# Spreading the one-time setup (layer-1 attention terms, rotary tables, mask and expert rows) over later steps of the first batch, with new scratch homes and filler matmuls that keep the PE clock up

A Trainium2 kernel in raw Bass, reviewed for correctness before it was run.

## The reference

~~~python
import numpy as np
import jax
import jax.numpy as jnp
def _softmax(x, axis=-1):
    return jax.nn.softmax(x, axis=axis)
def _gelu(x):
    return jax.nn.gelu(x, approximate=True)
def _silu(x):
    return jax.nn.silu(x)
def _sigmoid(x):
    return jax.nn.sigmoid(x)
def _layernorm(x, axis=-1, eps=1e-05):
    m = jnp.mean(x, axis=axis, keepdims=True)
    v = jnp.var(x, axis=axis, keepdims=True)
    return (x - m) / jnp.sqrt(v + eps)
def _scatter_add(tgt, idx, src, axis=0):
    return tgt.at[idx].add(src)
def _segment_sum(src, seg, n):
    return jax.ops.segment_sum(src, seg, n)
kernel_name = 'mk_xattn_ffn_d1_seqx_r8_9eff33'
def setup_inputs(seed: int=0):
    np.random.seed(seed)
    _w = jnp.asarray
    def _rec_inputs():
        import jax
        import jax.numpy as jnp
        _rk = jax.random.key(seed)
        x = 0.01048 + 0.1018 * jax.random.normal(jax.random.fold_in(_rk, 1), (4, 256, 256), jnp.float32)
        _lenS = 256 - jax.random.randint(jax.random.fold_in(_rk, 7), (4,), 0, max(1, 256 // 4) + 1, jnp.int32)
        _lenS2 = 256 - jax.random.randint(jax.random.fold_in(_rk, 8), (4,), 0, max(1, 256 // 4) + 1, jnp.int32)
        _ctx_512P = jax.random.normal(jax.random.fold_in(_rk, 11), (4, 16, 64), jnp.float32)
        _ctx_512c = jax.random.dirichlet(jax.random.fold_in(_rk, 511), 0.3 * jnp.ones((16,), jnp.float32), (4, 256))
        _ctx_512t = jnp.einsum('bsk,bkd->bsd', _ctx_512c, _ctx_512P)
        _ctx_512t = _ctx_512t * jax.lax.rsqrt(jnp.mean(jnp.square(_ctx_512t)) + 1e-12) * 0.953939
        ctx_512 = -0.000292821 + 1.00034 * (_ctx_512t + 0.3 * jax.random.normal(jax.random.fold_in(_rk, 611), (4, 256, 64), jnp.float32))
        return (x, ctx_512)
    x, ctx_512 = _rec_inputs()
    def _L0_xattn_setup():
        import jax, jax.numpy as jnp
        import numpy as np
        LRELU_ALPHA = 0.2
        MASK_VAL = -10000000000.0
        B, N, F_IN = (4, 256, 64)
        H, F_OUT = (8, 32)
        F_HID = H * F_OUT
        def gat_layer(x, adj, W, a_self, a_neigh, b):
            feat = jnp.einsum('nf,hfo->hno', x, W)
            attn_self = jnp.einsum('hno,ho->hn', feat, a_self)
            attn_neigh = jnp.einsum('hno,ho->hn', feat, a_neigh)
            e = attn_self[:, :, None] + attn_neigh[:, None, :]
            e = jax.nn.leaky_relu(e, LRELU_ALPHA)
            e = e + MASK_VAL * (1.0 - adj)[None, :, :]
            alpha = jax.nn.softmax(e, axis=-1)
            out = jnp.einsum('hnm,hmo->hno', alpha, feat) + b[:, None, :]
            out = jnp.transpose(out, (1, 0, 2)).reshape(out.shape[1], -1)
            return jax.nn.elu(out)
        key = jax.random.key(seed)
        ks = jax.random.split(key, 10)
        feats = jax.random.normal(ks[0], (B, N, F_IN), dtype=jnp.float32)
        a = (jax.random.uniform(ks[1], (B, N, N)) < 0.01).astype(jnp.float32)
        adj = jnp.maximum(a, jnp.eye(N, dtype=jnp.float32)[None])
        s0 = 1.0 / np.sqrt(F_IN)
        s1 = 1.0 / np.sqrt(F_HID)
        return {'feats': feats, 'adj': adj, 'W0': jax.random.normal(ks[2], (H, F_IN, F_OUT), dtype=jnp.float32) * s0, 'a_self0': jax.random.normal(ks[3], (H, F_OUT), dtype=jnp.float32) * 0.1, 'a_neigh0': jax.random.normal(ks[4], (H, F_OUT), dtype=jnp.float32) * 0.1, 'b0': jnp.zeros((H, F_OUT), dtype=jnp.float32), 'W1': jax.random.normal(ks[5], (H, F_HID, F_OUT), dtype=jnp.float32) * s1, 'a_self1': jax.random.normal(ks[6], (H, F_OUT), dtype=jnp.float32) * 0.1, 'a_neigh1': jax.random.normal(ks[7], (H, F_OUT), dtype=jnp.float32) * 0.1, 'b1': jnp.zeros((H, F_OUT), dtype=jnp.float32)}
    _L0_xattn_all = _L0_xattn_setup()
    _L0_xattn_in = {k: v for k, v in _L0_xattn_all.items() if k in ('W0', 'a_self0', 'a_neigh0', 'b0', 'W1', 'a_self1', 'a_neigh1', 'b1')}
    del _L0_xattn_all
    def _L0_ffn_setup():
        import jax, jax.numpy as jnp
        import numpy as np
        ROPE_THETA = 1000000.0
        TOP_K = 2
        def rmsnorm(x, w, eps=1e-06):
            xf = x.astype(jnp.float32)
            n = jax.lax.rsqrt(jnp.mean(xf * xf, axis=-1, keepdims=True) + eps)
            return (xf * n).astype(x.dtype) * w
        def rope_tables(seq_len, head_dim):
            freqs = 1.0 / ROPE_THETA ** (jnp.arange(0, head_dim, 2, dtype=jnp.float32) / head_dim)
            t = jnp.arange(seq_len, dtype=jnp.float32)
            f = jnp.outer(t, freqs)
            return (jnp.cos(f), jnp.sin(f))
        def apply_rope(x, cos, sin):
            half = x.shape[-1] // 2
            x1, x2 = (x[..., :half], x[..., half:])
            c = cos[None, None]
            s = sin[None, None]
            return jnp.concatenate([x1 * c - x2 * s, x2 * c + x1 * s], axis=-1)
        key = jax.random.key(seed)
        ks = jax.random.split(key, 8)
        B, S, D = (2, 256, 256)
        Hq, Hkv, hd = (16, 4, 128)
        E, I = (8, 176)
        sc = 0.02
        return {'hidden': jax.random.normal(ks[0], (B, S, D), jnp.float32), 'attn_norm_w': jnp.ones((D,), jnp.float32), 'q_w': jax.random.normal(ks[1], (Hq * hd, D), jnp.float32) * sc, 'k_w': jax.random.normal(ks[2], (Hkv * hd, D), jnp.float32) * sc, 'v_w': jax.random.normal(ks[3], (Hkv * hd, D), jnp.float32) * sc, 'o_w': jax.random.normal(ks[4], (D, Hq * hd), jnp.float32) * sc, 'q_norm_w': jnp.ones((hd,), jnp.float32), 'k_norm_w': jnp.ones((hd,), jnp.float32), 'ffn_norm_w': jnp.ones((D,), jnp.float32), 'gate_w': jax.random.normal(ks[5], (E, D), jnp.float32) * sc, 'wg': jax.random.normal(ks[6], (E, I, D), jnp.float32) * sc, 'wu': jax.random.normal(ks[7], (E, I, D), jnp.float32) * sc, 'wd': jax.random.normal(jax.random.fold_in(key, 99), (E, D, I), jnp.float32) * sc}
    _L0_ffn_all = _L0_ffn_setup()
    _L0_ffn_in = {k: v for k, v in _L0_ffn_all.items() if k in ('attn_norm_w', 'q_w', 'k_w', 'v_w', 'o_w', 'q_norm_w', 'k_norm_w', 'ffn_norm_w', 'gate_w', 'wg', 'wu', 'wd')}
    del _L0_ffn_all
    return {'x': x, 'ctx_512': ctx_512, 'L0_xattn_W0': _L0_xattn_in['W0'], 'L0_xattn_a_self0': _L0_xattn_in['a_self0'], 'L0_xattn_a_neigh0': _L0_xattn_in['a_neigh0'], 'L0_xattn_b0': _L0_xattn_in['b0'], 'L0_xattn_W1': _L0_xattn_in['W1'], 'L0_xattn_a_self1': _L0_xattn_in['a_self1'], 'L0_xattn_a_neigh1': _L0_xattn_in['a_neigh1'], 'L0_xattn_b1': _L0_xattn_in['b1'], 'L0_ffn_attn_norm_w': _L0_ffn_in['attn_norm_w'], 'L0_ffn_q_w': _L0_ffn_in['q_w'], 'L0_ffn_k_w': _L0_ffn_in['k_w'], 'L0_ffn_v_w': _L0_ffn_in['v_w'], 'L0_ffn_o_w': _L0_ffn_in['o_w'], 'L0_ffn_q_norm_w': _L0_ffn_in['q_norm_w'], 'L0_ffn_k_norm_w': _L0_ffn_in['k_norm_w'], 'L0_ffn_ffn_norm_w': _L0_ffn_in['ffn_norm_w'], 'L0_ffn_gate_w': _L0_ffn_in['gate_w'], 'L0_ffn_wg': _L0_ffn_in['wg'], 'L0_ffn_wu': _L0_ffn_in['wu'], 'L0_ffn_wd': _L0_ffn_in['wd']}
def reference(x, ctx_512, L0_xattn_W0, L0_xattn_a_self0, L0_xattn_a_neigh0, L0_xattn_b0, L0_xattn_W1, L0_xattn_a_self1, L0_xattn_a_neigh1, L0_xattn_b1, L0_ffn_attn_norm_w, L0_ffn_q_w, L0_ffn_k_w, L0_ffn_v_w, L0_ffn_o_w, L0_ffn_q_norm_w, L0_ffn_k_norm_w, L0_ffn_ffn_norm_w, L0_ffn_gate_w, L0_ffn_wg, L0_ffn_wu, L0_ffn_wd):
    import jax
    import jax.numpy as jnp
    def _L0_xattn_ref(feats, adj, W0, a_self0, a_neigh0, b0, W1, a_self1, a_neigh1, b1):
        import jax, jax.numpy as jnp
        import numpy as np
        LRELU_ALPHA = 0.2
        MASK_VAL = -10000000000.0
        B, N, F_IN = (4, 256, 64)
        H, F_OUT = (8, 32)
        F_HID = H * F_OUT
        def gat_layer(x, adj, W, a_self, a_neigh, b):
            feat = jnp.einsum('nf,hfo->hno', x, W)
            attn_self = jnp.einsum('hno,ho->hn', feat, a_self)
            attn_neigh = jnp.einsum('hno,ho->hn', feat, a_neigh)
            e = attn_self[:, :, None] + attn_neigh[:, None, :]
            e = jax.nn.leaky_relu(e, LRELU_ALPHA)
            e = e + MASK_VAL * (1.0 - adj)[None, :, :]
            alpha = jax.nn.softmax(e, axis=-1)
            out = jnp.einsum('hnm,hmo->hno', alpha, feat) + b[:, None, :]
            out = jnp.transpose(out, (1, 0, 2)).reshape(out.shape[1], -1)
            return jax.nn.elu(out)
        def per_graph(x, a):
            h = gat_layer(x, a, W0, a_self0, a_neigh0, b0)
            return gat_layer(h, a, W1, a_self1, a_neigh1, b1)
        return jax.vmap(per_graph)(feats, adj)
    def _L0_ffn_ref(hidden, attn_norm_w, q_w, k_w, v_w, o_w, q_norm_w, k_norm_w, ffn_norm_w, gate_w, wg, wu, wd):
        import jax, jax.numpy as jnp
        import numpy as np
        ROPE_THETA = 1000000.0
        TOP_K = 2
        def rmsnorm(x, w, eps=1e-06):
            xf = x.astype(jnp.float32)
            n = jax.lax.rsqrt(jnp.mean(xf * xf, axis=-1, keepdims=True) + eps)
            return (xf * n).astype(x.dtype) * w
        def rope_tables(seq_len, head_dim):
            freqs = 1.0 / ROPE_THETA ** (jnp.arange(0, head_dim, 2, dtype=jnp.float32) / head_dim)
            t = jnp.arange(seq_len, dtype=jnp.float32)
            f = jnp.outer(t, freqs)
            return (jnp.cos(f), jnp.sin(f))
        def apply_rope(x, cos, sin):
            half = x.shape[-1] // 2
            x1, x2 = (x[..., :half], x[..., half:])
            c = cos[None, None]
            s = sin[None, None]
            return jnp.concatenate([x1 * c - x2 * s, x2 * c + x1 * s], axis=-1)
        B, S, D = hidden.shape
        hd = q_norm_w.shape[0]
        Hq = q_w.shape[0] // hd
        Hkv = k_w.shape[0] // hd
        n_rep = Hq // Hkv
        h = rmsnorm(hidden, attn_norm_w)
        q = (h @ q_w.T).reshape(B, S, Hq, hd)
        k = (h @ k_w.T).reshape(B, S, Hkv, hd)
        v = (h @ v_w.T).reshape(B, S, Hkv, hd)
        q = rmsnorm(q, q_norm_w).transpose(0, 2, 1, 3)
        k = rmsnorm(k, k_norm_w).transpose(0, 2, 1, 3)
        v = v.transpose(0, 2, 1, 3)
        cos, sin = rope_tables(S, hd)
        q = apply_rope(q, cos, sin)
        k = apply_rope(k, cos, sin)
        k = jnp.repeat(k, n_rep, axis=1)
        v = jnp.repeat(v, n_rep, axis=1)
        scale = 1.0 / jnp.sqrt(jnp.float32(hd))
        scores = jnp.einsum('bhqd,bhkd->bhqk', q, k) * scale
        causal = jnp.tril(jnp.ones((S, S), bool))
        scores = jnp.where(causal[None, None], scores, jnp.finfo(scores.dtype).min)
        attn = jnp.einsum('bhqk,bhkd->bhqd', jax.nn.softmax(scores, axis=-1), v)
        attn = attn.transpose(0, 2, 1, 3).reshape(B, S, Hq * hd)
        hidden = hidden + attn @ o_w.T
        h2 = rmsnorm(hidden, ffn_norm_w)
        T = B * S
        E = gate_w.shape[0]
        tok = h2.reshape(T, D)
        probs = jax.nn.softmax(tok @ gate_w.T, axis=-1)
        topv, topi = jax.lax.top_k(probs, TOP_K)
        topw = topv / (jnp.sum(topv, axis=-1, keepdims=True) + 1e-09)
        combine = jnp.zeros((T, E), tok.dtype).at[jnp.arange(T)[:, None], topi].set(topw)
        eg = jnp.einsum('td,eid->eti', tok, wg)
        eu = jnp.einsum('td,eid->eti', tok, wu)
        eo = jnp.einsum('eti,edi->etd', jax.nn.silu(eg) * eu, wd)
        moe_out = jnp.einsum('te,etd->td', combine, eo).reshape(B, S, D)
        return hidden + moe_out
    x = x + _L0_xattn_ref(ctx_512, _layernorm(x, axis=-1), L0_xattn_W0, L0_xattn_a_self0, L0_xattn_a_neigh0, L0_xattn_b0, L0_xattn_W1, L0_xattn_a_self1, L0_xattn_a_neigh1, L0_xattn_b1)
    x = x + _L0_ffn_ref(_layernorm(x, axis=-1), L0_ffn_attn_norm_w, L0_ffn_q_w, L0_ffn_k_w, L0_ffn_v_w, L0_ffn_o_w, L0_ffn_q_norm_w, L0_ffn_k_norm_w, L0_ffn_ffn_norm_w, L0_ffn_gate_w, L0_ffn_wg, L0_ffn_wu, L0_ffn_wd)
    return x
_drawn_inputs = setup_inputs
def setup_inputs(seed=0):
    import zlib
    import numpy as np
    out = dict(_drawn_inputs(seed))
    spreads = {'L0_xattn_b0': (0.0, 0.1),
     'L0_xattn_b1': (0.0, 0.1),
     'L0_ffn_attn_norm_w': (1.0, 0.6),
     'L0_ffn_q_norm_w': (1.0, 0.6),
     'L0_ffn_k_norm_w': (1.0, 0.6),
     'L0_ffn_ffn_norm_w': (1.0, 0.6)}
    factors = {'L0_ffn_gate_w': 8.0, 'L0_ffn_wg': 8.0, 'L0_ffn_wu': 8.0, 'L0_ffn_wd': 8.0}
    for name, (base, spread) in spreads.items():
        noise = np.random.default_rng([zlib.crc32(name.encode()), seed]).standard_normal(out[name].shape)
        drawn = base * np.exp(spread * noise) if base else spread * noise
        out[name] = jnp.asarray(drawn.astype(out[name].dtype))
    for name, factor in factors.items():
        out[name] = (out[name] * factor).astype(out[name].dtype)
    return out
~~~

## The kernel before

This version passed the check below.

Parts that the change does not touch are left out, as marked.

~~~python
import concourse.bass as bass
from concourse import mybir
from contextlib import ExitStack
import math
import numpy as np
F32 = mybir.dt.float32
I32 = mybir.dt.int32
BF16 = mybir.dt.bfloat16
ALU = mybir.AluOpType
ACT = mybir.ActivationFunctionType
AX = mybir.AxisListType
P = 128
B, N, D = 4, 256, 256
T = N // P
KT = D // P
F_IN = 64
H, FO = 8, 32
FE = FO + 1
NP = 3
KZ = NP * 2 * H
HQ, HKV, HD = 16, 4, 128
G = HQ // HKV
E, I = 8, 176
EI = E * I
JT = EI // P
NU = 2 * T * 2
QU = (HQ + HKV) // G * T
LN_EPS, RMS_EPS = 1e-5, 1e-6
SCALE = float(HD) ** -0.5
MASKED = -1e30
MAGIC = 0x5F3759DF
C_ID = 0
C_PICK = C_ID + P
C_ONE = C_PICK + H
C_SELF = C_ONE + H
C_NEIGH = C_SELF + 1
C_TRI = C_NEIGH + 1
C_KEPT = C_TRI + E * E
C_COS = C_KEPT
C_SIN = C_COS + T * HD
C_CAUSAL = C_SIN + T * HD
C_END = C_CAUSAL + P
def constants():
    c = np.zeros((P, C_END), np.float32)
    c[:, C_ID:C_ID + P] = np.eye(P)
    c[:, C_CAUSAL:C_CAUSAL + P] = np.where(np.arange(P)[None, :] > np.arange(P)[:, None], MASKED, 0.0)
    freqs = (np.float32(1.0) / np.float32(1e6) ** (np.arange(0, HD, 2, dtype=np.float32) / np.float32(HD))).astype(np.float32)
    angle = np.outer(np.arange(N, dtype=np.float32), freqs).astype(np.float32)
    cos, sin = np.cos(angle), np.sin(angle)
    for t in range(T):
        rows = slice(t * P, (t + 1) * P)
        c[:, C_COS + t * HD:C_COS + (t + 1) * HD] = np.concatenate([cos[rows], cos[rows]], 1)
        c[:, C_SIN + t * HD:C_SIN + (t + 1) * HD] = np.concatenate([-sin[rows], sin[rows]], 1)
    for p in range(NP):
        for h in range(H):
            self_row, neigh_row = p * 2 * H + h, p * 2 * H + H + h
            c[neigh_row, C_PICK + h] = 1.0
            c[self_row, C_ONE + h] = 1.0
            c[self_row, C_SELF] = 1.0
            c[neigh_row, C_NEIGH] = 1.0
    for e in range(E):
        c[:, C_TRI + e * E:C_TRI + e * E + e] = 1.0
    spread = np.tile(np.repeat(np.eye(E, dtype=np.float32), I, axis=1), (NP, 1))
    return c, spread
N_B, N_P = 64, 36
STEPS = 48
SET, SEQ, XS = (0, 1, 0, 0), (0, 0, 1, 2), 3
BEHIND = 2
TERMS_AT = (1, 22)
PARTS_AT = (2, 24)
PAIRS_AT = (3, 26)
UNIT_AT = ((5, 6, 7, 8, 9, 10, 11, 12), (28, 29, 30, 31, 32, 33, 34, 35))
SCORE_LAG, TRANS_LAG, PV_LAG = 1, 4, 5
ELU_LAG = 1
MASK_AT = (2, 3, 4)
OUT_AT = 20
LN2_AT = (44, 44, 46)
HN_AT = 47
QKV_AT = (1, 2, 3, 4, 5, 6, 7, 8, 9, 10, 11, 11)
TURN_AT = (6, 7, 8, 9, 10, 11, 11, 12, 13, 14)
SCORE_AT = (10, 11, 12, 13, 14, 15, 16, 17, 18, 19, 20, 21)
SUM_AT = (12, 13, 14, 15, 15, 16, 17, 18, 19, 20, 21, 22)
PROBT_AT = (14, 15, 16, 17, 18, 19, 20, 21, 21, 22, 23, 24)
AV_AT = (15, 17, 18, 20, 21, 22, 23, 25)
OPROJ_AT = (24, 25, 26, 27, 28, 29, 30, 31)
NORM2_AT = ((27, 29), (31, 32))
H2T_AT = (31, 34)
GATE_AT = (35,)
HALF_AT = (32, 33, 34, 34)
UPDOWN_AT = (36, 37, 38, 38, 39, 40, 40, 41, 42, 43, 44)
MIXING = ((0, 0, 0), (0, 1, 3), (3, 4, 6), (6, 7, 9), (9, 10, 12), (12, 13, 15), (15, 16, 16)) + ((16, 16, 16),) * (JT - 7)
MIXT_AT = (41, 41)
MIX_AT = (42, 42, 43, 43, 44, 45)
DOWN_AT = (44, 45, 46, 47)
O_PARTS = len(OPROJ_AT) // T
KINDS = (("qkv", QKV_AT), ("turn", TURN_AT), ("score", SCORE_AT), ("probT", PROBT_AT), ("av", AV_AT),
         ("oproj", OPROJ_AT[::O_PARTS]), ("h2T", H2T_AT), ("gate", GATE_AT), ("updown", HALF_AT + UPDOWN_AT[len(HALF_AT):]),
         ("mixT", MIXT_AT), ("mix", MIX_AT), ("down", DOWN_AT[:T]))
assert all(SUM_AT[n] > SCORE_AT[n] and PROBT_AT[n] > SUM_AT[n] for n in range(3 * HKV))
assert all(AV_AT[2 * g] > PROBT_AT[3 * g] and AV_AT[2 * g + 1] > PROBT_AT[3 * g + 2] for g in range(HKV))
assert all(MIX_AT[p] >= UPDOWN_AT[min(2 * p + 1, JT - 1)] for p in range(len(MIX_AT)))
assert MIXT_AT[0] > UPDOWN_AT[6]
# ... lines 103 to 116 left out
SLOW = [("score", n) for n in range(3 * HKV)] + [("updown", n) for n in range(JT) if n not in (2, 3)] + [("qkv", n) for n in range(5)]
SLOW_BANKS, QUICK_BANKS = 2, 3
BANKS = SLOW_BANKS + QUICK_BANKS
PLAN = []
# ... lines 121 to 127 left out
ORDER = [w for s in range(STEPS) for w in work(s)]
PLACE, FILLS = {}, {}
# ... lines 130 to 136 left out
def block_program(nc, x, ctxT, w0, w1, gat_rows, norm_cols, qk_rows, wqkv, wo, wgate, wgu, wd, consts, spread, out):
    ctx = ExitStack()
    with ctx:
        def sb(name, shape, dt=F32):
            return ctx.enter_context(nc.sbuf_tensor(name, shape, dt))
        def pb(name, shape, dt=F32):
            return ctx.enter_context(nc.psum_tensor(name, shape, dt))
        def sem(name):
            return ctx.enter_context(nc.semaphore(name))
        cst = sb("cst", [P, C_KEPT])
        ident = cst[:, C_ID:C_ID + P]
        identb = sb("identb", [P, P], BF16)
        causal = sb("causal", [P, P], BF16)
        expert_rows = sb("expert_rows", [NP * E, EI], BF16)
        rows = sb("rows", [P, 6 * D])
        w0x = sb("w0x", [F_IN, D + 2 * H])
        w1x = sb("w1x", [P, KT, D + 2 * H])
        cols = sb("cols", [P, 2 * KT])
        rope_c = sb("rope_c", [P, 2, T, HD])
        rope_s = sb("rope_s", [P, 2, T, HD])
        wqkv_sb = sb("wqkv_sb", [P, KT, (HQ + 2 * HKV) * HD])
        wo_sb = sb("wo_sb", [P, HQ, D])
        wgate_sb = sb("wgate_sb", [P, KT, E])
        wgu_sb = sb("wgu_sb", [P, 2, KT, EI])
        wd_sb = sb("wd_sb", [P, JT, D])
        stats = [sb(f"stats{i}", [P, T, 6]) for i in range(2)]
# ... lines 163 to 176 left out
        hid = sb("hid", [P, T, D])
        hT = sb("hT", [P, KT, N])
        angles = x1[2][:, :, :].rearrange("p t d -> p (t d)")
        qkw, causal_in = hid[:, 0, :], hid[:, 1, 0:P]
        qT = sb("qT", [P, HQ, N])
        kT = sb("kT", [P, HKV, N])
        v_sb = sb("v_sb", [P, T, HKV * HD])
        prob = sb("prob", [P, 5, 2 * N])
        pT0 = sb("pT0", [P, G, P])
# ... lines 186 to 189 left out
            dims = dict(zip("abcd", shape))
            names = " ".join(dims)
            return spare_of(tile, at, math.prod(shape)).rearrange(f"p ({names}) -> p {names}", **dims)
        q_, k_, v_, e_, p1_ = qT[:, :, :], kT[:, :, :], v_sb[:, :, :], prob[:, :, :], pT1[:, :, :, :].rearrange("p m h q -> p (m h) q")
        p0_ = pT0[:, :, :]
        xin = [sb("xin", [P, T, D])[:, :, :], lent(k_, 0, (T, D))]
        cin = [sb("cin", [F_IN, N])[:, :], spare_of(p1_, 0, N)[0:F_IN, :]]
        maskv = [sb("maskv", [P, T, N])[:, :, :], lent(q_, 0, (T, N))]
        feat = [sb("feat", [P, T, H, FE])[:, :, :, :], lent(p1_, N, (T, H, FE))]
        partsT = [sb("partsT", [KZ, N], BF16)[:, :], spare_of(p0_, 0, N // 2)[0:KZ, :].bitcast(BF16)]
        pair_l = [sb("pair_l", [KZ, N], BF16)[:, :], spare_of(p0_, N // 2, N // 2)[0:KZ, :].bitcast(BF16)]
        pair_r = [sb("pair_r", [KZ, H, N], BF16)[:, :, :],
                  spare_of(v_, 0, H * N // 2)[0:KZ, :].bitcast(BF16).rearrange("p (h m) -> p h m", h=H)]
        zs = [sb("zs", [P, 2, 2 * N])[:, :, :], lent(q_, 512, (2, 2 * N))]
        lr = [sb("lr", [P, 2, 2 * N])[:, :, :], lent(q_, 1536, (2, 2 * N))]
        tt = [sb("tt", [P, 3, 2, N])[:, :, :, :], lent(q_, 2560, (3, 2, N))]
        gpT = [sb("gpT", [P, 3, 2, T, P])[:, :, :, :, :],
               lent(e_, 0, (3, 2, T * P)).rearrange("p a h (m i) -> p a h m i", m=T)]
        go = [rows[:, 2 * D:4 * D].rearrange("p (t d) -> p t d", t=T), lent(e_, 1536, (T, D))]
        gex = [sb("gex", [P, T, D])[:, :, :], lent(e_, 2048, (T, D))]
        gT = [sb("gT", [P, KT, N])[:, :, :], lent(k_, 512, (KT, N))]
        wprod = gex[0][:, 0, :]
        early = sb("early", [P, 6, G * HD])[:, :, :]
        raw, sq = early[:, 0:3, :], early[:, 3:6, :]
        m1 = sb("m1", [P, 4, G * HD])
        m2 = sb("m2", [P, 4, G * HD])
        hn = m2[:, 0, :].rearrange("p (t d) -> p t d", t=T)
        ssq = sb("ssq", [P, QU * G])
        rms = sb("rms", [P, QU * G])
        rms_a = sb("rms_a", [P, QU * G])
        h2_v = sb("h2_v", [P, T])
        h2_m = sb("h2_m", [P, T])
        h2_y = sb("h2_y", [P, T])
        h2_a = sb("h2_a", [P, T])
        smx = sb("smx", [P, 3 * HKV, G])
        sneg = sb("sneg", [P, 3 * HKV, G])
        ssum = sb("ssum", [P, 3 * HKV, G])
        srcp = sb("srcp", [P, 3 * HKV, G])
        oT = qT
        late = m1[:, :, :].rearrange("p a (t d) -> p a t d", t=T)
        hid2, osum, h2n = late[:, 0], late[:, 1], late[:, 2]
        ss2 = sb("ss2", [P, T])
        tokT = late[:, 3]
        lg = sb("lg", [P, T, E])
        lmx = sb("lmx", [P, T])
        lex = sb("lex", [P, T, E])
        spare = pT0[:, :, :].rearrange("p h q -> p (h q)")
# ... lines 237 to 242 left out
        ga = spare[:, 0:N]
        ah = early.rearrange("p a c -> p (a c)")[:, 0:JT * N].rearrange("p (j n) -> p j n", j=JT)
        yo = rows[:, 0:T * D].rearrange("p (t d) -> p t d", t=T)
        spread_in = ah[0:NP * E, :, :].rearrange("p j n -> p (j n)")[:, 0:EI]
        zb0, tb0, ob0 = pb("zb", [P, 512]), pb("tb", [P, 512]), pb("ob", [P, 512])
        bank = [pb(f"bank{k}", [P, 512]) for k in range(BANKS)]
        zb, tb, ob = [zb0, bank[0]], [tb0, bank[1]], [ob0, bank[2]]
        in_cst, in_w0, in_gat = sem("in_cst"), sem("in_w0"), sem("in_gat")
        in_qkv, in_o, in_gu, in_d = sem("in_qkv"), sem("in_o"), sem("in_gu"), sem("in_d")
        out_free = sem("out_free")
        setup_v, setup_done = sem("setup_v"), sem("setup_done")
        dve_a = sem("dve_a")
        hn_ready, ln_seed, pool_a, ln_ready, hid_ready = sem("hn_ready"), sem("ln_seed"), sem("pool_a"), sem("ln_ready"), sem("hid_ready")
# ... lines 256 to 265 left out
        dve_b = sem("dve_b")
        full = [sem(f"full{k}") for k in range(BANKS)]
        free = [sem(f"free{k}") for k in range(BANKS)]
        raw_ready, m1_ready, m2_ready = sem("raw_ready"), sem("m1_ready"), sem("m2_ready")
        k_ready, seed_ready, rms_ready, pool_b = sem("k_ready"), sem("seed_ready"), sem("rms_ready"), sem("pool_b")
# ... lines 271 to 297 left out
        def bank_of(w):
            return bank[PLACE[w][0]]
        def full_of(w):
            return full[PLACE[w][0]]
        def free_of(w):
            return free[PLACE[w][0]]
        @block.sync
        def _(sp):
            def load_inputs(b):
                i, q = SET[b], SEQ[b]
                if q:
                    sp.wait_ge(c_used[i], q)
                sp.dma_start(cin[i], ctxT[b]).then_inc(in_c[i], 16)
                if q:
                    sp.wait_ge(x_used[i], q)
                sp.dma_start(xin[i], x[b].rearrange("(t p) d -> p t d", p=P)).then_inc(in_x[i], 16)
            def store(b):
                for t in range(T):
                    sp.wait_ge(y_ready, b * T + t + 1)
                    sp.dma_start(out[b][t * P:(t + 1) * P, :], yo[:, t, :]).then_inc(out_free, 16)
            sp.dma_start(w0x[:, 0:D], w0).then_inc(in_w0, 16)
            sp.dma_start(rows[:, 0:2 * D], gat_rows[:, 0:2 * D]).then_inc(in_w0, 16)
            sp.dma_start(cst[:, :], consts[:, 0:C_KEPT]).then_inc(in_cst, 16)
            load_inputs(0)
            load_inputs(1)
            sp.dma_start(rows[:, 2 * D:6 * D], gat_rows[:, 2 * D:6 * D]).then_inc(in_gat, 16)
            sp.dma_start(w1x[:, :, 0:D], w1.rearrange("(k p) n -> p k n", p=P)).then_inc(in_gat, 16)
            sp.dma_start(spread_in, spread).then_inc(in_gat, 16)
            sp.dma_start(cols[:, :], norm_cols).then_inc(in_gat, 16)
            sp.dma_start(qkw, qk_rows).then_inc(in_gat, 16)
            sp.dma_start(angles, consts[:, C_COS:C_CAUSAL]).then_inc(in_gat, 16)
            sp.dma_start(causal_in, consts[:, C_CAUSAL:C_END]).then_inc(in_gat, 16)
            sp.dma_start(wqkv_sb[:, :, :], wqkv.rearrange("(k p) n -> p k n", p=P)).then_inc(in_qkv, 16)
            sp.dma_start(wo_sb[:, :, :], wo.rearrange("(h p) n -> p h n", p=P)).then_inc(in_o, 16)
            sp.dma_start(wgate_sb[:, :, :], wgate.rearrange("(k p) n -> p k n", p=P)).then_inc(in_gu, 16)
            for m in range(2):
                sp.dma_start(wgu_sb[:, m, :, :], wgu[m].rearrange("(k p) n -> p k n", p=P)).then_inc(in_gu, 16)
            sp.dma_start(wd_sb[:, :, :], wd.rearrange("(j p) n -> p j n", p=P)).then_inc(in_d, 16)
            for b in range(2, B):
                load_inputs(b)
            for b in range(B):
                store(b)
            sp.wait_ge(out_free, 16 * T * (B + 1))
        @block.tensor
        def _(pe):
            def gat(b, a):
                i, q = SET[b], SEQ[b]
                for l in range(2):
                    operands = [(cin[i], w0x)] if l == 0 else [(gT[i][:, k, :], w1x[:, k, :]) for k in range(KT)]
                    if a == TERMS_AT[l]:
                        if l == 0:
                            pe.wait_ge(in_c[i], (q + 1) * 16)
                        else:
                            pe.wait_ge(t_free[i], t_value(q, 0, NU + 2) + 1)
                            pe.nop(nofuse=True)
                        pe.wait_ge(t_free[i], t_value(q, l, 0))
                        for t in range(T):
# ... lines 355 to 357 left out
                        mm.then_inc(t_full[i], 1)
                    if a == PARTS_AT[l]:
                        pe.wait_ge(parts_ready[i], q * 2 + l + 1)
                        pe.wait_ge(t_free[i], t_value(q, l, 1))
                        pe.nop(nofuse=True)
                        for t in range(T):
                            mm = pe.transpose(tb[i][0:KZ, t * P // 2:(t + 1) * P // 2].bitcast(BF16),
                                              parts[i][:, t, :, :].rearrange("p a c -> p (a c)"), identb[:, :])
                        mm.then_inc(t_full[i], 1)
                        pe.wait_ge(z_free[i], z_value(q, l, 0))
# ... lines 368 to 372 left out
                    for k in units(l, a):
# ... lines 374 to 379 left out
                        pe.matmul(zb[i][:, :], pair_l[i][:, t * P:(t + 1) * P],
                                  pair_r[i][:, 2 * hp:2 * hp + 2, :].rearrange("k h m -> k (h m)"), start=True, stop=True)\
                          .then_inc(z_full[i], 1)
                    for k in units(l, a - TRANS_LAG):
# ... lines 384 to 423 left out
            def fill(b, w):
# ... lines 425 to 466 left out
                elif kind == "turn":
                    for h in range(G):
# ... lines 469 to 471 left out
                        else:
                            pe.matmul(dst, m1[:, n % 4, src], ident, is_transpose=True, start=True, stop=False)
                            mm = pe.matmul(dst, m2[:, n % 4, src], ident, is_transpose=True, start=False, stop=True)
                elif kind == "score":
                    nk = P * (t + 1)
                    heads = range(G) if t == 0 else range(2 * (j - 1), 2 * (j - 1) + 2)
                    for i, h in enumerate(heads):
                        pe.matmul(ps[:, i * nk:(i + 1) * nk], qT[:, G * g + h, t * P:(t + 1) * P], kT[:, g, 0:nk],
                                  start=True, stop=False)
                        mm = pe.matmul(ps[:, (i + 1) * nk - P:(i + 1) * nk], identb[:, :], causal[:, :], start=False, stop=True)
                elif kind == "probT":
                    g, j = divmod(n, 3)
# ... lines 484 to 491 left out
                elif kind == "av":
                    if t == 0:
                        mm = pe.matmul(ps[:, :], v_sb[:, 0, g * HD:(g + 1) * HD], pT0[:, :, :].rearrange("p h q -> p (h q)"),
                                       start=True, stop=True)
                    else:
                        for m in range(T):
                            mm = pe.matmul(ps[:, :], v_sb[:, m, g * HD:(g + 1) * HD],
                                           pT1[:, m, :, :].rearrange("p h q -> p (h q)"), start=(m == 0), stop=(m == T - 1))
                elif kind == "h2T":
                    for k in range(KT):
                        mm = pe.transpose(ps[:, k * P:(k + 1) * P], h2n[:, n, k * P:(k + 1) * P], ident)
                elif kind == "gate":
                    for t in range(T):
                        for k in range(KT):
                            mm = pe.matmul(ps[:, t * E:(t + 1) * E], tokT[:, k, t * P:(t + 1) * P], wgate_sb[:, k, :],
                                           start=(k == 0), stop=(k == KT - 1))
                elif kind == "updown":
                    mm = experts_in(n, 0, P if n < len(HALF_AT) else N)
                elif kind == "mixT":
                    mm = pe.transpose(ps[0:NP * E, 0:P // 2].bitcast(BF16), mixp[:, n, :, :].rearrange("p a e -> p (a e)"), identb[:, :])
                elif kind == "mix":
                    for i, j in enumerate(range(2 * n, min(2 * n + 2, JT))):
                        mm = pe.matmul(ps[:, i * N:(i + 1) * N], expert_rows[:, j * P:(j + 1) * P], mixT[:, :], start=True, stop=True)
                if kind not in ("oproj", "down") and not (kind == "updown" and n < len(HALF_AT)):
                    mm.then_inc(full[bk], 1)
            def product(w, t, lhs, rhs, k0, k1, end):
                for k in range(k0, k1):
                    mm = pe.matmul(bank_of(w)[:, 0:D], lhs[:, k, t * P:(t + 1) * P], rhs[:, k, :], start=(k == 0), stop=(k == end - 1))
                if k1 == end:
                    mm.then_inc(full_of(w), 1)
            def long_products(b, s):
                for n in [n for n, at in enumerate(OPROJ_AT) if at == s]:
                    t, part = divmod(n, O_PARTS)
                    product(("oproj", t), t, oT, wo_sb, part * HQ // O_PARTS, (part + 1) * HQ // O_PARTS, HQ)
                for n in [n for n, at in enumerate(UPDOWN_AT[:len(HALF_AT)]) if at == s]:
                    emptied(pe, b, ("h2T", T - 1))
                    pe.nop(nofuse=True)
                    experts_in(n, P, N).then_inc(full_of(("updown", n)), 1)
                for n in [n for n, at in enumerate(DOWN_AT) if at == s]:
                    part, t = divmod(n, T)
                    if t == 0 and part == 1:
                        emptied_all(pe, b, [("mix", p) for p in range(3, (JT + 1) // 2)])
                    product(("down", t), t, ah, wd_sb, *((0, 6), (6, JT))[part], JT)
            pe.wait_ge(in_cst, 16)
            pe.wait_ge(setup_done, 1)
            for what, b, s in PLAN:
                if what == "gat":
                    if b == 0 and s == TERMS_AT[1]:
                        pe.wait_ge(setup_done, 2)
                    gat(b, s)
                elif what == "prep":
                    prep(b, s)
                else:
                    if b == 0 and s == 0:
                        pe.wait_ge(setup_done, 3)
                        pe.wait_ge(in_qkv, 16)
                        pe.wait_ge(in_o, 16)
                        pe.wait_ge(in_gu, 48)
                        pe.wait_ge(in_d, 16)
                        pe.wait_ge(z_free[1], z_value(0, 1, NU) + 1)
                        pe.wait_ge(t_free[1], t_value(0, 1, NU + 1) + 1)
                        pe.wait_ge(o_free[1], 2 * T + 1)
                    for w in work(s):
                        fill(b, w)
                    long_products(b, s)
        @block.scalar
        def _(act):
            def gat(b, a):
                i, q = SET[b], SEQ[b]
                for l in range(2):
                    if a == PARTS_AT[l]:
                        act.wait_ge(z_full[i], z_value(q, l, 0))
                        act.activation(feat[i][:, :, :, 0:FO], zb[i][:, :].rearrange("p (t h o) -> p t h o", t=T, h=H), ACT.Copy)\
                           .then_inc(z_free[i], 1)
# ... lines 566 to 581 left out
                    for t in range(T):
                        if a == done(l, t) + ELU_LAG:
                            act.wait_ge(gout_ready[i], q * 2 * T + l * T + t + 1)
                            act.activation(gex[i][:, t, :], go[i][:, t, :], ACT.Exp).then_inc(gexp_ready[i], 1)
            def empty(b, w):
                kind, n = w
# ... lines 588 to 632 left out
            for what, b, s in PLAN:
                if what == "gat":
                    gat(b, s)
                elif what == "tail":
                    if b == 0 and s == 0:
                        act.wait_ge(setup_done, 3)
                    for w in use(s):
                        empty(b, w)
        @block.gpsimd
        def _(pool):
            links, links_a = [0], [0]
            def link(b, ins):
                links[0] += 1
                ins.then_inc(pool_b, 1)
                pool.wait_ge(pool_b, links[0])
            def link_a(b, ins):
                links_a[0] += 1
                ins.then_inc(pool_a, 1)
                pool.wait_ge(pool_a, links_a[0])
            def newton(link, b, y, a, v):
                link(b, pool.tensor_tensor(a, y, y, ALU.mult))
                link(b, pool.tensor_tensor(a, a, v, ALU.mult))
# ... lines 655 to 697 left out
            def part(b, w):
# ... lines 699 to 713 left out
                elif kind == "oproj":
                    pool.wait_ge(hid2_ready, b * T + n + 1)
                    pool.tensor_tensor(osum[:, n, :], x1[b % XS][:, n, :], hid2[:, n, :], ALU.add).then_inc(osum_ready, 1)
            def normalise(b, s):
                for n in summed(s):
# ... lines 719 to 724 left out
                    ins.then_inc(prob_ready, 1)
            pool.wait_ge(setup_done, 1)
            for what, b, s in PLAN:
                if what == "gat":
# ... lines 729 to 731 left out
                else:
                    if b == 0 and s == 0:
                        pool.wait_ge(setup_done, 3)
                    for w in use(s):
                        part(b, w)
                    normalise(b, s)
        @block.vector
        def _(dve):
# ... lines 740 to 749 left out
            def mark_b(ins):
                count[1] += 1
                ins.then_inc(dve_b, 1)
                return count[1]
            def first_guess(link, b, y, a, v):
                link(b, dve.tensor_scalar(a.bitcast(I32), v.bitcast(I32), 1, None, ALU.logical_shift_right))
                link(b, dve.tensor_scalar(y.bitcast(I32), a.bitcast(I32), -1, MAGIC, ALU.mult, ALU.add))
            def newton(link, b, y, a, v):
                link(b, dve.scalar_tensor_tensor(a, y, -0.5, y, ALU.mult, ALU.mult))
                link(b, dve.tensor_tensor(a, a, v, ALU.mult))
# ... lines 760 to 765 left out
            def gat(b, a):
# ... lines 767 to 783 left out
                for l in range(2):
# ... lines 785 to 792 left out
                    if a == PARTS_AT[l]:
# ... lines 794 to 796 left out
                        dve.tensor_scalar(pair_l[i][:, :], partsT[i][:, :], cst[0:KZ, C_SELF:C_SELF + 1], cst[0:KZ, C_NEIGH:C_NEIGH + 1],
                                          ALU.mult, ALU.add).then_inc(pair_l_ready[i], 1)
                    if l == 0 and a == PAIRS_AT[0] + 1:
                        dve.wait_ge(z_full[i], z_value(q, 0, 0))
# ... lines 801 to 864 left out
            def part(b, w):
                kind, n = w
                ps = bank_of(w)
                if kind == "qkv" and n not in (2, 3):
# ... lines 869 to 879 left out
                    if u in (1, 5, 9):
# ... lines 881 to 884 left out
                        link_b(b, dve.tensor_scalar(a.bitcast(I32), v.bitcast(I32), 1, None, ALU.logical_shift_right))
                        dve.tensor_scalar(y.bitcast(I32), a.bitcast(I32), -1, MAGIC, ALU.mult, ALU.add).then_inc(seed_ready, 1)
                elif kind == "qkv" and n == 3:
                    dve.wait_ge(m2_ready, b * QU + 5)
# ... lines 889 to 920 left out
                elif kind == "oproj":
                    filled(dve, b, w)
                    if n == 0:
                        dve.wait_ge(hid_ready, b + 1)
                        dve.nop(nofuse=True)
                    dve.tensor_tensor(hid2[:, n, :], ps[:, 0:D], hid[:, n, :], ALU.add).then_inc(free_of(w), 1)
                    emptied(dve, b, w)
                    dve.tensor_tensor_reduce(h2n[:, n, :], hid2[:, n, :], hid2[:, n, :], 1.0, 0.0, ALU.mult, ALU.add, ss2[:, n:n + 1])\
# ... lines 929 to 965 left out
                elif kind == "down":
                    filled(dve, b, w)
                    dve.wait_ge(osum_ready, b * T + n + 1)
                    dve.wait_ge(out_free, (b + 1) * 16 * T)
                    dve.tensor_tensor(yo[:, n, :], osum[:, n, :], ps[:, 0:D], ALU.add).then_inc(free_of(w), 1)
                    emptied(dve, b, w)
                    dve.sem_inc(y_ready, 1)
# ... lines 973 to 977 left out
            def second_norm(b, s):
                for t in range(T):
                    one = slice(t, t + 1)
                    y, a, m = h2_y[:, one], h2_a[:, one], h2_m[:, one]
                    if s == NORM2_AT[t][0]:
                        first_guess(link_b, b, y, a, h2_v[:, one])
                    if s in NORM2_AT[t]:
                        for _ in range(1 if s == NORM2_AT[t][0] else 2):
                            link_b(b, dve.scalar_tensor_tensor(a, y, m, y, ALU.mult, ALU.mult))
                            link_b(b, dve.scalar_tensor_tensor(y, a, 1.5, y, ALU.add, ALU.mult))
                    if s == NORM2_AT[t][1]:
                        dve.tensor_scalar(h2n[:, t, :], hid2[:, t, :], h2_y[:, one], None, ALU.mult).then_inc(h2n_ready, 1)
            def mixing(b, i):
                wide = [P, T, E, E]
                mine, other = lex[:, :, :].unsqueeze(3).broadcast_to(wide), lex[:, :, :].unsqueeze(2).broadcast_to(wide)
                tri = cst[:, C_TRI:C_TRI + E * E].rearrange("p (e j) -> p e j", e=E).unsqueeze(1).broadcast_to(wide)
                sums = lmx[:, :].unsqueeze(2).broadcast_to([P, T, E])
                if i == 0:
                    dve.wait_ge(lexp_ready, (b + 1) * T)
                else:
                    dve.wait_ge(dve_b, mixed[0])
                dve.nop(nofuse=True)
                if i in (0, 8):
                    ins = dve.tensor_reduce(lmx[:, :], lex[:, :, :], AX.X, ALU.add)
                elif i in (1, 10):
                    ins = dve.reciprocal(lmx[:, :], lmx[:, :])
                elif i in (2, 11):
                    ins = dve.tensor_tensor(lex[:, :, :], lex[:, :, :], sums, ALU.mult)
                elif i == 3:
                    dve.tensor_tensor(cmp1, other, mine, ALU.is_gt)
                    ins = dve.tensor_tensor(cmp2, other, mine, ALU.is_ge)
                elif i == 4:
                    ins = dve.tensor_tensor(cmp2, cmp2, tri, ALU.mult)
                elif i == 5:
                    ins = dve.tensor_tensor(cmp1, cmp1, cmp2, ALU.max)
                elif i == 6:
                    ins = dve.tensor_reduce(rank[:, :, :], cmp1, AX.X, ALU.add)
                elif i == 7:
                    ins = dve.scalar_tensor_tensor(lex[:, :, :], rank[:, :, :], 2.0, lex[:, :, :], ALU.is_lt, ALU.mult)
                elif i == 9:
                    ins = dve.tensor_scalar(lmx[:, :], lmx[:, :], 1e-9, None, ALU.add)
                elif i == 12:
                    ins = dve.tensor_copy(mixp[:, :, 0, :], lex[:, :, :])
                elif i == 13:
                    ins = dve.tensor_tensor(rank[:, :, :], lex[:, :, :], mixp[:, :, 0, :], ALU.subtract)
                elif i == 14:
                    ins = dve.tensor_copy(mixp[:, :, 1, :], rank[:, :, :])
                elif i == 15:
                    dve.tensor_tensor(mixp[:, :, 2, :], rank[:, :, :], mixp[:, :, 1, :], ALU.subtract).then_inc(mix_ready, 1)
                    return
                mixed[0] = mark_b(ins)
            n_setup = [0]
            def link(ins):
                n_setup[0] += 1
                ins.then_inc(setup_v, 1)
                dve.wait_ge(setup_v, n_setup[0])
            def apply_terms(l):
                for k in range(1 if l == 0 else KT):
                    wx = w0x[:, :] if l == 0 else w1x[:, k, :]
                    np_ = F_IN if l == 0 else P
                    for v in range(2):
                        link(dve.tensor_tensor(wprod[0:np_, :], wx[:, 0:D], rows[0:np_, (2 * l + v) * D:(2 * l + v + 1) * D], ALU.mult))
                        link(dve.tensor_reduce(wx[:, D + v * H:D + (v + 1) * H], wprod[0:np_, :].rearrange("p (h o) -> p h o", h=H),
                                               AX.X, ALU.add))
            def rope_tables():
                for m in range(2):
                    for t in range(T):
                        w_ = qkw[:, m * HD:(m + 1) * HD]
                        link(dve.tensor_tensor(rope_c[:, m, t, :], angles[:, t * HD:(t + 1) * HD], w_, ALU.mult))
                        for c in range(2):
                            half = slice(c * HD // 2, (c + 1) * HD // 2)
                            sines = angles[:, (T + t) * HD + c * HD // 2:(T + t) * HD + (c + 1) * HD // 2]
                            other = qkw[:, m * HD + (1 - c) * HD // 2:m * HD + (2 - c) * HD // 2]
                            link(dve.tensor_tensor(rope_s[:, m, t, half], sines, other, ALU.mult))
            dve.wait_ge(in_w0, 32)
            apply_terms(0)
            dve.wait_ge(in_cst, 16)
            link(dve.tensor_copy(identb[:, :], ident))
            for i in range(2):
                for t in range(T):
                    link(dve.memset(feat[i][:, t, :, FO:FE], 1.0))
                dve.sem_inc(z_free[i], 1)
                dve.sem_inc(t_free[i], 1)
                dve.sem_inc(o_free[i], 1)
                dve.sem_inc(lrelu_done[i], 2)
            dve.sem_inc(m1_ready, 3)
            dve.sem_inc(m2_ready, 3)
            dve.sem_inc(out_free, 16 * T)
            for k in range(BANKS):
                dve.sem_inc(free[k], 1)
            dve.sem_inc(setup_done, 1)
            for what, b, s in PLAN:
                if what == "gat":
                    gat(b, s)
                    if b == 0 and s == PARTS_AT[0]:
                        dve.wait_ge(in_gat, 112)
                        apply_terms(1)
                        dve.sem_inc(setup_done, 1)
                    if b == 0 and s == PARTS_AT[1]:
                        rope_tables()
                        link(dve.tensor_copy(causal[:, :], causal_in))
                        link(dve.tensor_copy(expert_rows[:, :], spread_in))
                        dve.sem_inc(setup_done, 1)
                elif what == "prep":
                    prep(b, s)
                else:
                    for w in use(s):
                        part(b, w)
                    second_norm(b, s)
                    reciprocals(b, s)
            assert count[1] == B * N_B, count
def kernel(**inputs):
    import numpy as _np
    import concourse.bacc as _bacc
    from concourse import mybir as _mybir
    from concourse.bass_utils import run_bass_kernel_spmd as _run
    i = {k: _np.asarray(v) for k, v in inputs.items()}
    g = {k[len("L0_xattn_"):]: v for k, v in i.items() if k.startswith("L0_xattn_")}
    f = {k[len("L0_ffn_"):]: v for k, v in i.items() if k.startswith("L0_ffn_")}
    def on_rows(*vectors):
        return _np.concatenate([_np.broadcast_to(v.reshape(1, -1), (P, v.size)) for v in vectors], 1)
    arrays = {
        "x": i["x"],
        "ctxT": i["ctx_512"].transpose(0, 2, 1),
        "w0": g["W0"].transpose(1, 0, 2).reshape(F_IN, D),
        "w1": g["W1"].transpose(1, 0, 2).reshape(D, D),
        "gat_rows": on_rows(g["a_self0"], g["a_neigh0"], g["a_self1"], g["a_neigh1"], g["b0"], g["b1"]),
        "norm_cols": _np.concatenate([f["attn_norm_w"].reshape(KT, P).T, f["ffn_norm_w"].reshape(KT, P).T], 1),
        "qk_rows": on_rows(f["q_norm_w"], f["k_norm_w"]),
        "wqkv": _np.concatenate([f["q_w"], f["k_w"], f["v_w"]], 0).T,
# ... lines 1108 to 1116 left out
    args = [nc.dram_tensor(k, v.shape, _mybir.dt.from_np(v.dtype), kind="ExternalInput").ap() for k, v in arrays.items()]
    args.append(nc.dram_tensor("out_dram", (B, N, D), _mybir.dt.float32, kind="ExternalOutput").ap())
# ... lines 1119 to 1122 left out
~~~

## The change

The vector engine used to stop at step 2 of batch 0 for every setup load, then did the layer-1 terms and later the rotary tables in single blocks. The change cuts that work into pieces, run by `setup(s)` at steps 15–16 and 39–41, where the engine has slack. The layer-1 attention rows and the product scratch move into `early` and `m1`, which are idle until the first tail, so the pieces can run beside the live GAT buffers. Short runs of throwaway matmuls into an unused PSUM bank keep the PE busy, and so at full clock, during batch 0.

~~~diff
--- before.py
+++ after.py
@@ -65,8 +65,11 @@
 N_B, N_P = 64, 36
 STEPS = 48
 SET, SEQ, XS = (0, 1, 0, 0), (0, 0, 1, 2), 3
 BEHIND = 2
+TERMS1_AT, ROPE_AT = (15, 16), (39, 40, 41)
+WAKE = {2: 3, 7: 4, 8: 14, 19: 3, 20: 3, 21: 3, 22: 3, 23: 3, 24: 3, 25: 3, 26: 3, 27: 3, 28: 3, 30: 4, 31: 14, 43: 20}
+WAKE.update({s: 2 for s in tuple(range(9, 19)) + tuple(range(32, 43))})
 TERMS_AT = (1, 22)
 PARTS_AT = (2, 24)
 PAIRS_AT = (3, 26)
 UNIT_AT = ((5, 6, 7, 8, 9, 10, 11, 12), (28, 29, 30, 31, 32, 33, 34, 35))
@@ -207,12 +210,12 @@
                lent(e_, 0, (3, 2, T * P)).rearrange("p a h (m i) -> p a h m i", m=T)]
         go = [rows[:, 2 * D:4 * D].rearrange("p (t d) -> p t d", t=T), lent(e_, 1536, (T, D))]
         gex = [sb("gex", [P, T, D])[:, :, :], lent(e_, 2048, (T, D))]
         gT = [sb("gT", [P, KT, N])[:, :, :], lent(k_, 512, (KT, N))]
-        wprod = gex[0][:, 0, :]
         early = sb("early", [P, 6, G * HD])[:, :, :]
         raw, sq = early[:, 0:3, :], early[:, 3:6, :]
         m1 = sb("m1", [P, 4, G * HD])
+        wprod, rows1 = m1[:, 0, 0:D], early[:, 4, :]
         m2 = sb("m2", [P, 4, G * HD])
         hn = m2[:, 0, :].rearrange("p (t d) -> p t d", t=T)
         ssq = sb("ssq", [P, QU * G])
         rms = sb("rms", [P, QU * G])
@@ -319,9 +322,10 @@
             sp.dma_start(rows[:, 0:2 * D], gat_rows[:, 0:2 * D]).then_inc(in_w0, 16)
             sp.dma_start(cst[:, :], consts[:, 0:C_KEPT]).then_inc(in_cst, 16)
             load_inputs(0)
             load_inputs(1)
-            sp.dma_start(rows[:, 2 * D:6 * D], gat_rows[:, 2 * D:6 * D]).then_inc(in_gat, 16)
+            sp.dma_start(rows1, gat_rows[:, 2 * D:4 * D]).then_inc(in_gat, 16)
+            sp.dma_start(rows[:, 4 * D:6 * D], gat_rows[:, 4 * D:6 * D]).then_inc(in_gat, 16)
             sp.dma_start(w1x[:, :, 0:D], w1.rearrange("(k p) n -> p k n", p=P)).then_inc(in_gat, 16)
             sp.dma_start(spread_in, spread).then_inc(in_gat, 16)
             sp.dma_start(cols[:, :], norm_cols).then_inc(in_gat, 16)
             sp.dma_start(qkw, qk_rows).then_inc(in_gat, 16)
@@ -531,8 +535,11 @@
                     part, t = divmod(n, T)
                     if t == 0 and part == 1:
                         emptied_all(pe, b, [("mix", p) for p in range(3, (JT + 1) // 2)])
                     product(("down", t), t, ah, wd_sb, *((0, 6), (6, JT))[part], JT)
+            def keep_clock(n):
+                for _ in range(n):
+                    pe.matmul(bank[BANKS - 1][:, :], identb[:, :], identb[:, :].unsqueeze(1).broadcast_to([P, 4, P]), start=True, stop=True)
             pe.wait_ge(in_cst, 16)
             pe.wait_ge(setup_done, 1)
             for what, b, s in PLAN:
                 if what == "gat":
@@ -540,8 +547,10 @@
                         pe.wait_ge(setup_done, 2)
                     gat(b, s)
                 elif what == "prep":
                     prep(b, s)
+                    if b == 0:
+                        keep_clock(WAKE.get(s, 0))
                 else:
                     if b == 0 and s == 0:
                         pe.wait_ge(setup_done, 3)
                         pe.wait_ge(in_qkv, 16)
@@ -1030,28 +1039,40 @@
             def link(ins):
                 n_setup[0] += 1
                 ins.then_inc(setup_v, 1)
                 dve.wait_ge(setup_v, n_setup[0])
-            def apply_terms(l):
-                for k in range(1 if l == 0 else KT):
-                    wx = w0x[:, :] if l == 0 else w1x[:, k, :]
-                    np_ = F_IN if l == 0 else P
-                    for v in range(2):
-                        link(dve.tensor_tensor(wprod[0:np_, :], wx[:, 0:D], rows[0:np_, (2 * l + v) * D:(2 * l + v + 1) * D], ALU.mult))
-                        link(dve.tensor_reduce(wx[:, D + v * H:D + (v + 1) * H], wprod[0:np_, :].rearrange("p (h o) -> p h o", h=H),
-                                               AX.X, ALU.add))
-            def rope_tables():
-                for m in range(2):
-                    for t in range(T):
-                        w_ = qkw[:, m * HD:(m + 1) * HD]
-                        link(dve.tensor_tensor(rope_c[:, m, t, :], angles[:, t * HD:(t + 1) * HD], w_, ALU.mult))
-                        for c in range(2):
-                            half = slice(c * HD // 2, (c + 1) * HD // 2)
-                            sines = angles[:, (T + t) * HD + c * HD // 2:(T + t) * HD + (c + 1) * HD // 2]
-                            other = qkw[:, m * HD + (1 - c) * HD // 2:m * HD + (2 - c) * HD // 2]
-                            link(dve.tensor_tensor(rope_s[:, m, t, half], sines, other, ALU.mult))
+            def apply_terms(l, k):
+                wx = w0x[:, :] if l == 0 else w1x[:, k, :]
+                np_ = F_IN if l == 0 else P
+                for v in range(2):
+                    row = rows[0:np_, v * D:(v + 1) * D] if l == 0 else rows1[:, v * D:(v + 1) * D]
+                    link(dve.tensor_tensor(wprod[0:np_, :], wx[:, 0:D], row, ALU.mult))
+                    link(dve.tensor_reduce(wx[:, D + v * H:D + (v + 1) * H], wprod[0:np_, :].rearrange("p (h o) -> p h o", h=H),
+                                           AX.X, ALU.add))
+            def rope_tables(m):
+                for t in range(T):
+                    w_ = qkw[:, m * HD:(m + 1) * HD]
+                    link(dve.tensor_tensor(rope_c[:, m, t, :], angles[:, t * HD:(t + 1) * HD], w_, ALU.mult))
+                    for c in range(2):
+                        half = slice(c * HD // 2, (c + 1) * HD // 2)
+                        sines = angles[:, (T + t) * HD + c * HD // 2:(T + t) * HD + (c + 1) * HD // 2]
+                        other = qkw[:, m * HD + (1 - c) * HD // 2:m * HD + (2 - c) * HD // 2]
+                        link(dve.tensor_tensor(rope_s[:, m, t, half], sines, other, ALU.mult))
+            def setup(s):
+                if s == TERMS1_AT[0]:
+                    dve.wait_ge(in_gat, 128)
+                if s in TERMS1_AT:
+                    apply_terms(1, TERMS1_AT.index(s))
+                if s == TERMS1_AT[1]:
+                    dve.sem_inc(setup_done, 1)
+                if s in ROPE_AT[:2]:
+                    rope_tables(ROPE_AT.index(s))
+                if s == ROPE_AT[2]:
+                    link(dve.tensor_copy(causal[:, :], causal_in))
+                    link(dve.tensor_copy(expert_rows[:, :], spread_in))
+                    dve.sem_inc(setup_done, 1)
             dve.wait_ge(in_w0, 32)
-            apply_terms(0)
+            apply_terms(0, 0)
             dve.wait_ge(in_cst, 16)
             link(dve.tensor_copy(identb[:, :], ident))
             for i in range(2):
                 for t in range(T):
@@ -1068,17 +1089,10 @@
             dve.sem_inc(setup_done, 1)
             for what, b, s in PLAN:
                 if what == "gat":
                     gat(b, s)
-                    if b == 0 and s == PARTS_AT[0]:
-                        dve.wait_ge(in_gat, 112)
-                        apply_terms(1)
-                        dve.sem_inc(setup_done, 1)
-                    if b == 0 and s == PARTS_AT[1]:
-                        rope_tables()
-                        link(dve.tensor_copy(causal[:, :], causal_in))
-                        link(dve.tensor_copy(expert_rows[:, :], spread_in))
-                        dve.sem_inc(setup_done, 1)
+                    if b == 0:
+                        setup(s)
                 elif what == "prep":
                     prep(b, s)
                 else:
                     for w in use(s):
~~~

## The check

The check is the build for the chip, then a run in the instruction-level simulator with its race detector on. The run must end, and the outputs must be finite and agree with the reference within bounds. The ways it can end:

A. it passes
B. a data race: two accesses to the same memory (SBUF, PSUM or DRAM) that nothing orders, a PSUM bank conflict among them
C. a semaphore race: a wait that different increments can meet, or an increment or clear that is not ordered with a wait and can change what the wait sees
D. deadlock or hang: instructions wait on each other for ever, whether the build finds the cycle, the simulator stops, or the run times out
E. NaN or inf turns up in an output or on the way
F. wrong values: finite, but they differ from the reference by more than the check allows
G. a read of memory that was never written or still holds another tile's data, or an access out of bounds
H. the build refuses the kernel: no space, an operand or instruction that the hardware rules do not allow, or a check of the builder such as low-precision accumulation
I. the chip stops the program with an error

## The review, before the run

**Setup loads and `in_gat`.** There are now eight loads: `rows1`, `rows[:, 4D:6D]`, `w1x`, `spread_in`, `cols`, `qkw`, `angles` and `causal_in`. 8 × 16 = 128, which matches `dve.wait_ge(in_gat, 128)`. The count is right; the position of the wait is the issue. It moved from `PARTS_AT[0]` = 2 to `TERMS1_AT[0]` = 15, and `setup(s)` runs after `gat(b, s)` in the same step.

**Who needs `in_gat` data before step 15.** `rows[:, 4D:6D]` holds `b0` and `b1`. Layer 0 needs `b0` before the ELU, because ACT takes `Exp` of `go` after `gout_ready`. The bias is per column, so it cannot ride as an ACT per-partition bias and must already be in `go`.

When that happens:
- One row tile of PV output is H·FE = 8·33 = 264 fp32 columns, so a 512-column `ob` bank holds only one `t`. The wait `o_free[1], 2 * T + 1` agrees with one fill per (layer, t).
- Units are therefore t-major, and t = 0 is units 0–3 at steps 5, 6, 7, 8.
- With `PV_LAG` = 5, the last PV product of t = 0 is at step 13. `done(0, 0)` is then 13, perhaps 14, and ACT's `Exp` follows one step later.

So the bias add for t = 0 comes at step 13 or 14. Even at 15 it would precede `setup(15)`.

In the old code the step-2 wait covered this read without saying so, directly on DVE or through DVE's later semaphores if Pool does the add. Now nothing visible orders the DMA write of `rows[:, 4 * D:6 * D]` before it. `setup_done` 1 follows only `in_w0` and `in_cst`. The `in_x` and `in_c` semaphores belong to other DMAs. The Trainium skill's DMA page says queue order does not order completion; only the full semaphore count does.

The load is issued early, so by step 13 the bytes have probably landed and the values would be right. The race detector should still report an unordered DMA write and engine read. The omitted lines could hold another wait, but one left at 112 would be met by any seven of the eight loads and would prove nothing.

**Checked and found safe.**
- `rows1 = early[:, 4, :]` is flat 2048–2559 and `spread_in` is flat 0–1407, so they are disjoint. The tail's users of `early` wait for `setup_done` 3.
- `wprod` in `m1[:, 0, 0:D]`: the tail's Pool and ACT work waits for `setup_done` 3, and DVE itself waits for each setup instruction through `link`. Leaving `gex[0]` is needed, since ACT writes it from about step 14.
- `go[0]` occupies `rows[:, 2D:4D]`. No DMA writes there now, and `rows1` survives until steps 15–16.
- `w1x` term columns: `setup_done` 2 is raised after step 16, and PE waits for it at step 22.
- `qkw`, `causal_in` and `angles` live in `hid` and `x1[2]`. They are read at steps 39–41, and batch 0 should write `hid` only after `LN2_AT` = 44. `x1[2]` belongs to batch 2.
- `setup_done` still reaches 3, at step 41, before tail 0. DVE's `in_gat` wait depends on no engine, so no cycle appears.
- `keep_clock` writes `bank[4]`. Set 1 borrows banks 0–2 only, and the last filler is at step 43. Later fills come from PE in order with `start=True`, and nothing reads the filler. `identb` is covered by `setup_done` 1.
- The filler's moving operand is `[P, 4, P]` with a zero step, 512 columns against a 512-column output. It should be accepted, with a little doubt over a shape check.
- Numerics: the arithmetic is unchanged.

**Least trusted place.** The layer-0 read of `b0` in batch 0, now ahead of the only visible `in_gat` wait.

A 15%, B 69%, C 3%, D 2%, E 1%, F 2%, G 4%, H 4%, I 0%.

Forecast: B

## The result

The version failed with a data race.

~~~text
RaceCondition: Single-core race (core 0)
READ(rows) without proper synchronization with prior op WRITE(rows) that updates in_gat to 32, but this READ only waited on in_gat >= 0. The prior op is SDMA packets on HWDGE queue of SP (qSPDynamicHW) engines 0,1,2,3,4,5,6,7,8,9,10,11,12,13,14,15 (#8 on engine 0).
Prior Instruction I-60 :  SP DMACopy out=[dt.float32@rows_set+1024:[[1536, 128], [1, 512]]] in=[dt.float32@gat_rows_dram_set+1024:[[1536, 128], [1, 512]]] queue=qSPDynamicHW mode=Copy oob_is_err=True cce_op=AluOpType.bypass single_packet=False ant_dge_precooked=True  update:S[in_gat]+=16
Current Instruction I-6228 : DVE TensorTensor wait:S[o_free0]>=2 out=[dt.float32@rows_set+512:[[1536, 128], [1, 256]]] in=[dt.float32@rows_set+512:[[1536, 128], [1, 256]], dt.float32@rows_set+1024:[[1536, 128], [1, 256]]] op=AluOpType.add  update:S[gout_ready0]++1
~~~

## The repair

A later version passed the same check. Against the failing version:

~~~diff
--- before.py
+++ after.py
@@ -1052,19 +1052,19 @@
                 for t in range(T):
                     w_ = qkw[:, m * HD:(m + 1) * HD]
                     link(dve.tensor_tensor(rope_c[:, m, t, :], angles[:, t * HD:(t + 1) * HD], w_, ALU.mult))
                     for c in range(2):
                         half = slice(c * HD // 2, (c + 1) * HD // 2)
                         sines = angles[:, (T + t) * HD + c * HD // 2:(T + t) * HD + (c + 1) * HD // 2]
                         other = qkw[:, m * HD + (1 - c) * HD // 2:m * HD + (2 - c) * HD // 2]
                         link(dve.tensor_tensor(rope_s[:, m, t, half], sines, other, ALU.mult))
             def setup(s):
-                if s == TERMS1_AT[0]:
+                if s == UNIT_AT[0][-1]:
                     dve.wait_ge(in_gat, 128)
                 if s in TERMS1_AT:
                     apply_terms(1, TERMS1_AT.index(s))
                 if s == TERMS1_AT[1]:
                     dve.sem_inc(setup_done, 1)
                 if s in ROPE_AT[:2]:
                     rope_tables(ROPE_AT.index(s))
                 if s == ROPE_AT[2]:
                     link(dve.tensor_copy(causal[:, :], causal_in))
~~~

## Why

**The fault.** The only printed wait on `in_gat` moved too late. Before the change, DVE ran `dve.wait_ge(in_gat, 112)` after `gat(0, 2)`, since `PARTS_AT[0]` is 2. Seven loads raised `in_gat`, and 7 × 16 = 112, so everything DVE did later came after all seven. The change raises the count correctly to 128 for eight loads. It places the wait at `if s == TERMS1_AT[0]:`, which is step 15, and `setup(s)` runs after `gat(b, s)`.

The wait had several readers behind it. The visible ones on DVE are `apply_terms(1, ...)`, `rope_tables` and the two copies, and all of them moved later together with it. One in the omitted lines is the layer-0 bias add inside `gat`, which did not move.

**How the message comes about.**
- The write is `rows_set+1024`, 512 wide. With `D` = 256 this is `sp.dma_start(rows[:, 4 * D:6 * D], ...)`, columns 1024–1535, which hold `b0` and `b1`. It is the second load on `in_gat`, hence "updates in_gat to 32".
- The read is a DVE add with output `rows_set+512` and second input `rows_set+1024`, 256 wide. Columns 512–767 are `go[0]` at t = 0, and 1024–1279 are `b0`.
- Its wait is `o_free0>=2`. Setup seeds `o_free[0]` with 1, so 2 is the first increment after the seed. That makes it the first add of set 0: batch 0, layer 0, t = 0.
- The t = 0 units start at steps 5–8 if units go row tile by row tile, and `PV_LAG` is 5. The last PV product is then at step 13, so the add comes at step 13 or soon after.
- The wait comes after `gat(0, 15)`. "only waited on in_gat >= 0" says that no wait on that semaphore stood before the read.

**The repair.** It changes one line: the condition becomes `if s == UNIT_AT[0][-1]:`, which is step 12. DVE now waits for all 128 after `gat(0, 12)`, in its own program order, before the first bias add at step 13 or later. This is a cure and not a silencing. The wait is on the full count of the loads concerned, and it stands on the engine that reads. The layer-1 terms, the rotary pieces and the two copies stay at steps 15–16 and 39–41, still behind that wait. It cannot close a cycle, because none of the eight loads waits for any engine: `load_inputs(0)` and `load_inputs(1)` have `SEQ` 0, and the others carry no wait.

**Lines with nothing to do with it.** The repair leaves these as they were, and the repaired version passes:
- the new homes `rows1` and `wprod`;
- the count 128;
- `keep_clock` and `WAKE`;
- the splitting of `apply_terms` and `rope_tables`.

Splitting the rows load in two is not the cause either. One load of columns 512–1535 would still have been read before a wait at step 15 (not run).

**What is not settled.** The text of the bias add, `done` and `PLAN` are left out, so its exact step is inferred from the schedule constants. The checker stopped at the first race. The printed run does not say whether other reads of `in_gat` loads were also uncovered. The passing repair shows only that the check finds none remaining.

## On a chip

On a chip the add could read stale bytes in place of `b0` and give wrong values, since the Trainium skill's page on DMA says that only the full semaphore count shows the data has landed. The code issues this load early and with no wait in front of it, while the read comes many steps later, so the bytes would probably be there in time. No chip run is shown.

## The review in hindsight

The forecast was right, in letter and in place. The deciding step was to treat the moved wait as covering every later reader, and not only the setup pieces that moved with it: "Who needs `in_gat` data before step 15". It then took `b0` from `rows[:, 4D:6D]`, argued that the bias must already be in `go` before ACT's `Exp`, and dated the add from `UNIT_AT` and `PV_LAG`. The conclusion "Even at 15 it would precede `setup(15)`" made it independent of the exact step, so long as that is no later than 15, because `gat(b, s)` runs first.

The review also separated a correct count from a late position: "The count is right; the position of the wait is the issue". It left open whether DVE or Pool did the add; the message shows DVE.

One side remark is right but can be taken further: it says that a wait left at 112 "would be met by any seven of the eight loads". With eight loads in flight on one semaphore, early engine increments of several loads can add up to 112 even before seven are complete. This does not touch the verdict.

## What to carry to other kernels

When a wait is moved later, list every reader of every buffer whose load raises that semaphore, including readers in code the change does not touch, and date each against the new place. An early wait can order reads far from it without saying so, and a correct count does not make up for a late position. When setup is spread over a pipeline's steps, keep the wait ahead of the first consumer of any load it covers, whatever happens to the rest of the work; here step 12 was early enough and step 15 was not.
